# Degree-normalised graph convolution with bias, residual add and layer norm

A Trainium2 kernel in raw Bass, and a series of changes to it. Each change is traced through the code, then its result is given.

The row sweep loads each 128-row panel of `adj` in four quarters into `raw`, sums its rows for the degree, and builds that panel's `y` from `x`, `w_t` and `dis`; for group g it also transposes the first g chunks and multiplies them with `y` tiles already made, saving the result through `spill` to `partial`. The column sweep loads the remaining chunks already transposed, nine per turn for two panels, and finishes both panels with `add_up` and `normalise`. Each operand is split into a high and a low part: the scalar engine writes `hi`, the vector engine writes `lo`, and the tensor engine accumulates the products in the two banks of `prod`. The gpsimd engine computes the powers and stores the results, and the sync engine loads the matrix. Counting semaphores such as `hi_done`, `lo_done`, `chunk_used`, `prod_read` and `spill_out` order the engines.

## The reference

~~~python
import numpy as np
import jax
import jax.numpy as jnp
def _softmax(x, axis=-1):
    return jax.nn.softmax(x, axis=axis)
def _gelu(x):
    return jax.nn.gelu(x, approximate=True)
def _silu(x):
    return jax.nn.silu(x)
def _sigmoid(x):
    return jax.nn.sigmoid(x)
def _layernorm(x, axis=-1, eps=1e-05):
    m = jnp.mean(x, axis=axis, keepdims=True)
    v = jnp.var(x, axis=axis, keepdims=True)
    return (x - m) / jnp.sqrt(v + eps)
def _scatter_add(tgt, idx, src, axis=0):
    return tgt.at[idx].add(src)
def _segment_sum(src, seg, n):
    return jax.ops.segment_sum(src, seg, n)
kernel_name = 'mk_adj_resnorm_d1_adj_r2_5ab0a3'
def setup_inputs(seed: int=0):
    np.random.seed(seed)
    _w = jnp.asarray
    def _rec_inputs():
        import jax
        import jax.numpy as jnp
        _gk = jax.random.key(seed)
        x = -0.0002928 + 1 * jax.random.normal(jax.random.fold_in(_gk, 1), (8192, 256), jnp.float32)
        _a = jax.random.bernoulli(jax.random.fold_in(_gk, 2), 0.00195312, (8192, 8192))
        _a = jnp.logical_or(_a, jnp.swapaxes(_a, -1, -2))
        _a = jnp.logical_or(_a, jnp.eye(8192, dtype=bool))
        _af = _a.astype(jnp.float32)
        _af = _af * jax.random.uniform(jax.random.fold_in(_gk, 3), (8192, 8192), jnp.float32, 0.05, 1)
        adj = _af
        return (x, adj)
    x, adj = _rec_inputs()
    def _L0_gnn_setup():
        import jax, jax.numpy as jnp
        import numpy as np
        EPS = 1e-08
        key = jax.random.key(seed)
        k1, k2, k3, k4 = jax.random.split(key, 4)
        N, IN, OUT = (4096, 256, 256)
        x = jax.random.normal(k1, (N, IN), dtype=jnp.float32)
        adj = jax.random.uniform(k2, (N, N), dtype=jnp.float32)
        W = jax.random.normal(k3, (OUT, IN), dtype=jnp.float32) * (1.0 / np.sqrt(IN))
        b = jax.random.normal(k4, (OUT,), dtype=jnp.float32) * 0.01
        return {'x': x, 'adj': adj, 'W': W, 'b': b}
    _L0_gnn_all = _L0_gnn_setup()
    _L0_gnn_in = {k: v for k, v in _L0_gnn_all.items() if k in ('W', 'b')}
    del _L0_gnn_all
    return {'x': x, 'adj': adj, 'L0_gnn_W': _L0_gnn_in['W'], 'L0_gnn_b': _L0_gnn_in['b']}
def reference(x, adj, L0_gnn_W, L0_gnn_b):
    import jax
    import jax.numpy as jnp
    def _L0_gnn_ref(x, adj, W, b):
        import jax, jax.numpy as jnp
        import numpy as np
        EPS = 1e-08
        deg = adj.sum(axis=1)
        dis = (deg + EPS) ** (-0.5)
        a_norm = dis[:, None] * adj * dis[None, :]
        h = a_norm @ x
        return h @ W.T + b
    x = _layernorm(x + _L0_gnn_ref(x, adj, L0_gnn_W, L0_gnn_b), axis=-1)
    return x
_drawn_inputs = setup_inputs
def setup_inputs(seed=0):
    import zlib
    import numpy as np
    out = dict(_drawn_inputs(seed))
    spreads = {}
    factors = {'L0_gnn_b': 6.272}
    for name, (base, spread) in spreads.items():
        noise = np.random.default_rng([zlib.crc32(name.encode()), seed]).standard_normal(out[name].shape)
        drawn = base * np.exp(spread * noise) if base else spread * noise
        out[name] = jnp.asarray(drawn.astype(out[name].dtype))
    for name, factor in factors.items():
        out[name] = (out[name] * factor).astype(out[name].dtype)
    return out
~~~

## The kernel

This version passes the check below.

~~~python
import concourse.bass as bass
from concourse import mybir
from concourse.alu_op_type import AluOpType as ALU
from contextlib import ExitStack
F32 = mybir.dt.float32
F32R = mybir.dt.float32r
ACT = mybir.ActivationFunctionType
AX_X = mybir.AxisListType.X
P = 128
N = 8192
D = 256
Q = 32
PANELS = N // P
TILES = 8
CHUNKS = PANELS // TILES
GROUPS = CHUNKS
CW = TILES * P
QUARTERS = 4
QW = N // QUARTERS
QT = QW // P
ROWGROUPS = P // Q
RING = 3
DEG_EPS = 1e-8
NORM_EPS = 1e-5
FIRST_CHUNKS = TILES * sum(range(GROUPS))
FIRST_PANELS = PANELS - TILES
TURN = CHUNKS + 1
FOLD_AFTER = 0
SPREAD_AFTER, SAVE_AFTER, DEGREES_AFTER, Y_AFTER = 0, 1, 2, 5
def dve_sums(g):
    return (0, 2) if g <= 2 else (0,) if g == 3 else ()
def split_by(g, k):
    return -(-(k + 1) * g // QUARTERS)
def rows_base(g):
    return TILES * sum(range(g))
def cols_base(g):
    return FIRST_CHUNKS + TILES * TURN * g
def ring_slot(t, period):
    return 1 if period > 1 and period % RING == 1 and t == period - 1 else t % RING
def ring_distances():
    periods = [("rows", g, g) for g in range(1, GROUPS)] + [("cols", g, TURN) for g in range(GROUPS // 2)]
    used, n, found = {}, 0, {}
    for sweep, g, period in periods:
        least = [RING] * period
        for _ in range(TILES):
            for t in range(period):
                slot = ring_slot(t, period)
                least[t] = min(least[t], n - used.get(slot, -RING))
                used[slot] = n
                n += 1
        found[sweep, g] = least
    return found
def gnn_kernel(nc, adj_rows, adj_cols, x, x_t, w_t, bias, out, partial):
    x_panels = x.rearrange("(n p) d -> n p d", p=P)
    out_panels = out.rearrange("(n p) d -> n p d", p=P)
    ctx = ExitStack()
    with ctx:
        def sb(name, shape, dt=F32):
            return ctx.enter_context(nc.sbuf_tensor(name, shape, dt))
        def sem(name):
            return ctx.enter_context(nc.semaphore(name))
        raw = sb("raw", [P, QUARTERS, QW])
        tr = sb("tr", [P, 2, CW])
        hi = sb("hi", [P, RING, CW], F32R)
        lo = sb("lo", [P, RING, CW], F32R)
        y = sb("y", [P, PANELS, 2 * D], F32R)
        wt_sb = sb("wt_sb", [P, 2, D])
        xt_sb = sb("xt_sb", [P, 2, P])
        bias_sb = sb("bias_sb", [P, D])
        same_row = sb("same_row", [P, Q])
        minus_half = sb("minus_half", [P, 1])
        ones = sb("ones", [P, 1])
        sums = sb("sums", [P, 2, QUARTERS, ROWGROUPS])
        row_sum = sb("row_sum", [P, ROWGROUPS])
        spread = sb("spread", [P, ROWGROUPS, Q])
        deg_col = sb("deg_col", [P, 1])
        dis = sb("dis", [P, PANELS])
        spill = sb("spill", [P, D])
        raw_more = sb("raw_more", [P, CW])
        res = tr[:, 0, :].rearrange("p (i j d) -> p i j d", i=2, j=2)
        part = tr[:, 1, :].rearrange("p (i j d) -> p i j d", i=2, j=2)
        z = sb("z", [P, 2, D])
        stats = sb("stats", [P, 6])
        mean_var = sb("mean_var", [P, 2])
        var_eps = sb("var_eps", [P, 1])
        rstd = sb("rstd", [P, 1])
        prod = ctx.enter_context(nc.psum_tensor("prod", [P, 2, 2 * D], F32))
        y_ps = ctx.enter_context(nc.psum_tensor("y_ps", [P, 2 * D], F32))
        deg_ps = ctx.enter_context(nc.psum_tensor("deg_ps", [P, 2 * D], F32))
        unused = ctx.enter_context(nc.psum_tensor("unused", [P, ROWGROUPS, QW // ROWGROUPS], F32))
        rows_in = [sem(f"rows_in{k}") for k in range(QUARTERS)]
        cols_in = [sem(f"cols_in{k}") for k in range(TURN)]
        const_in = sem("const_in")
        xt_in = sem("xt_in")
        res_in = sem("res_in")
        consts_made = sem("consts_made")
        summed = [sem(f"summed{k}") for k in range(QUARTERS)]
        transposed = sem("transposed")
        hi_done = sem("hi_done")
        lo_done = sem("lo_done")
        chunk_used = sem("chunk_used")
        row_sum_done = sem("row_sum_done")
        spread_done = sem("spread_done")
        fold_done = sem("fold_done")
        deg_done = sem("deg_done")
        dis_done = sem("dis_done")
        y_ps_done = sem("y_ps_done")
        y_hi_done = sem("y_hi_done")
        y_done = sem("y_done")
        half_read = sem("half_read")
        prod_read = sem("prod_read")
        spill_out = sem("spill_out")
        res_done = sem("res_done")
        z_done = sem("z_done")
        stats_done = sem("stats_done")
        mean_var_done = sem("mean_var_done")
        var_done = sem("var_done")
        rstd_done = sem("rstd_done")
        out_done = sem("out_done")
        out_stored = [sem(f"out_stored{j}") for j in range(2)]
        block = ctx.enter_context(nc.Block())
        def wait_apart(eng, semaphore, count):
            eng.compute_val(count)
            eng.wait_ge(consts_made, 3 + ROWGROUPS)
            eng.wait_ge(semaphore, count)
        def raw_chunk(slot):
            return raw[:, slot // 2, slot % 2 * CW:(slot % 2 + 1) * CW] if slot < CHUNKS else raw_more[:, :]
        distances = ring_distances()
        def turn_chunk(g, t):
            return (0, g + t) if t < CHUNKS - g else (1, t - 1)
        def turn_panels(g, i):
            return g * TILES + i, (GROUPS - 1 - g) * TILES + i
        def res_loads(g, i):
            return (3 * TILES if g > 0 else 0) + max(g - 1, 0) * 4 * TILES + (4 if g > 0 else 3) * (i + 1)
        @block.sync
        def _(sp):
            def load_quarter(p, k):
                sp.dma_start(raw[:, k, :], adj_rows[p, k, :, :]).then_inc(rows_in[k], 16)
            def wait_quarter_used(g, p, q, k):
                wait_apart(sp, summed[k], p + 1)
                if g > 2 * k:
                    wait_apart(sp, transposed, rows_base(g) + q * g + min(g, 2 * k + 2))
            for k in range(QUARTERS):
                load_quarter(0, k)
            for g in range(GROUPS):
                last = g == GROUPS - 1
                with sp.Fori(0, TILES - 1 if last else TILES) as q:
                    p = g * TILES + q
                    for k in range(QUARTERS):
                        wait_quarter_used(g, p, q, k)
                        load_quarter(p + 1, k)
            def load_chunk(g, i, t):
                j, c = turn_chunk(g, t)
                sp.dma_start(raw_chunk(t), adj_cols[turn_panels(g, i)[j], c, :, :]).then_inc(cols_in[t], 16)
            def load_res(g, i):
                turn = g * TILES + i
                if not isinstance(turn, int) or turn > 0:
                    wait_apart(sp, res_in, 16 * res_loads(g, i - 1))
                if not isinstance(turn, int) or turn > 1:
                    wait_apart(sp, z_done, 2 * turn - 2)
                for j, p in enumerate(turn_panels(g, i)):
                    sp.dma_start(res[:, i % 2, j, :], x_panels[p, :, :]).then_inc(res_in, 16)
                    if g > 0 or j > 0:
                        sp.dma_start(part[:, i % 2, j, :], partial[p, :, :]).then_inc(res_in, 16)
            load_chunk(0, 0, TURN - 1)
            for t in range(CHUNKS):
                if t % 2 == 0:
                    wait_quarter_used(GROUPS - 1, PANELS - 1, TILES - 1, t // 2)
                load_chunk(0, 0, t)
            sp.wait_ge(lo_done, FIRST_CHUNKS)
            sp.wait_ge(spill_out, 16 * FIRST_PANELS)
            load_res(0, 0)
            def load_turn(g, i):
                for t in range(TURN):
                    wait_apart(sp, lo_done, cols_base(g) + (i - 1) * TURN + t + 1)
                    load_chunk(g, i, t)
                    if t == 2:
                        load_res(g, i)
            load_turn(0, 1)
            for g in range(GROUPS // 2):
                with sp.Fori(2 if g == 0 else 0, TILES) as i:
                    load_turn(g, i)
        @block.gpsimd
        def _(pool):
            pool.dma_start(wt_sb[:, :, :], w_t).then_inc(const_in, 16)
            pool.dma_start(bias_sb[:, :], bias).then_inc(const_in, 16)
            pool.dma_start(xt_sb[:, :, :], x_t[0, :, :, :]).then_inc(xt_in, 16)
            pool.memset(minus_half[:, :], -0.5).then_inc(consts_made, 1)
            pool.memset(ones[:, :], 1.0).then_inc(consts_made, 1)
            pool.memset(same_row[:, :], 0.0).then_inc(consts_made, 1)
            for a in range(ROWGROUPS):
                pool.wait_ge(consts_made, 3 + a)
                pool.affine_select(out=same_row[:, :], in_=same_row[:, :], compare_op=ALU.not_equal, fill=1.0,
                                   base=-Q * a, pattern=[[-1, Q]], channel_multiplier=1).then_inc(consts_made, 1)
            def powers(p):
                wait_apart(pool, deg_done, p + 1)
                pool.tensor_tensor(dis[:, bass.ds(p, 1)], deg_col[:, :], minus_half[:, :], ALU.pow)\
                    .then_inc(dis_done, 1)
            def store_partial(p):
                pool.wait_ge(prod_read, p - TILES + 1)
                pool.dma_start(partial[p, :, :], spill[:, :]).then_inc(spill_out, 16)
            def load_xt(p):
                pool.wait_ge(y_ps_done, p)
                pool.dma_start(xt_sb[:, :, :], x_t[p, :, :, :]).then_inc(xt_in, 16)
            with pool.Fori(1, TILES + 1) as p:
                powers(p - 1)
                load_xt(p)
            with pool.Fori(TILES + 1, PANELS) as p:
                powers(p - 1)
                load_xt(p)
                store_partial(p - 1)
            powers(PANELS - 1)
            store_partial(PANELS - 1)
            def add_bias(g, i):
                wait_apart(pool, res_in, 16 * res_loads(g, i))
                for j in range(2):
                    pool.tensor_tensor(res[:, i % 2, j, :], res[:, i % 2, j, :], bias_sb[:, :], ALU.add)\
                        .then_inc(res_done, 1)
            def finish(g, i):
                for j, p in enumerate(turn_panels(g, i)):
                    done = 2 * (g * TILES + i) + j + 1
                    pool.wait_ge(var_done, done)
                    pool.tensor_tensor(rstd[:, :], var_eps[:, :], minus_half[:, :], ALU.pow).then_inc(rstd_done, 1)
                    pool.wait_ge(out_done, done)
                    pool.dma_start(out_panels[p, :, :], z[:, j, :]).then_inc(out_stored[j], 16)
            for g in range(GROUPS // 2):
                with pool.Fori(0, TILES) as i:
                    add_bias(g, i)
                    finish(g, i)
            for j in range(2):
                pool.wait_ge(out_stored[j], 16 * PANELS // 2)
        @block.scalar
        def _(act):
            def sum_quarter(g, p, k):
                act.wait_ge(rows_in[k], 16 * (p + 1))
                before = [j for j in range(k) if j not in dve_sums(g)]
                if before:
                    act.wait_ge(summed[before[-1]], p + 1)
                elif not isinstance(p, int) or p > 0:
                    act.wait_ge(summed[QUARTERS - 1], p)
                for r in range(ROWGROUPS):
                    ins = act.activation(unused[:, r, :], raw[:, k, r * QW // ROWGROUPS:(r + 1) * QW // ROWGROUPS],
                                         ACT.Copy, accum_out=sums[:, p % 2, k, r:r + 1])
                ins.then_inc(summed[k], 1)
            def high_part(src, n, slot, distance):
                used = n - distance + 1
                if not isinstance(used, int) or used > 0:
                    act.wait_ge(chunk_used, used)
                act.activation(hi[:, slot, :], src, ACT.Copy).then_inc(hi_done, 1)
            def y_high(p):
                act.wait_ge(dis_done, p + 1)
                act.wait_ge(y_ps_done, p + 1)
                act.activation(y[:, p, 0:D], y_ps[:, 0:D], ACT.Copy, scale=dis[:, bass.ds(p, 1)])\
                    .then_inc(y_hi_done, 1)
            def rows_panel(g, q):
                p, n0 = g * TILES + q, rows_base(g) + q * g
                if not isinstance(p, int) or p > 1:
                    act.wait_ge(row_sum_done, p - 1)
                for k in range(QUARTERS):
                    if k not in dve_sums(g):
                        sum_quarter(g, p, k)
                    for c in range(split_by(g, k - 1), split_by(g, k)):
                        act.wait_ge(transposed, n0 + c + 1)
                        high_part(tr[:, c % 2, :], n0 + c, ring_slot(c, g), distances["rows", g][c])
                    if k == 2 and (not isinstance(p, int) or p > 0):
                        y_high(p - 1)
            for g in range(GROUPS):
                peeled = {0: 2, 1: 1}.get(g, 0)
                for q in range(peeled):
                    rows_panel(g, q)
                with act.Fori(peeled, TILES) as q:
                    rows_panel(g, q)
            def cols_turn(g, i):
                for t in range(TURN):
                    act.wait_ge(cols_in[t], 16 * (g * TILES + i + 1))
                    high_part(raw_chunk(t), cols_base(g) + i * TURN + t, ring_slot(t, TURN),
                              distances["cols", g][t])
                    if (g, t) == (0, 1) and isinstance(i, int):
                        y_high(PANELS - 1)
            cols_turn(0, 0)
            for g in range(GROUPS // 2):
                with act.Fori(1 if g == 0 else 0, TILES) as i:
                    cols_turn(g, i)
        @block.vector
        def _(dve):
            dve.wait_ge(consts_made, 3 + ROWGROUPS)
            def transpose(g, n0, c):
                split = n0 + c - 1 if c >= 2 else n0
                if not isinstance(split, int) or split > 0:
                    dve.wait_ge(lo_done, split)
                k, h = c // 2, c % 2 * TILES
                blocks = raw[:, k, :].rearrange("p (r t c) -> p t r c", r=ROWGROUPS, c=Q)[:, h:h + TILES]
                dve.transpose(tr[:, c % 2, :].rearrange("p (t r c) -> p t r c", t=TILES, c=Q), blocks)\
                    .then_inc(transposed, 1)
            def low_part(src, n, slot):
                dve.wait_ge(hi_done, n + 1)
                dve.tensor_tensor(lo[:, slot, :], src, hi[:, slot, :].bitcast(F32), ALU.subtract)\
                    .then_inc(lo_done, 1)
            def sum_quarter(p, k):
                dve.wait_ge(rows_in[k], 16 * (p + 1))
                dve.tensor_reduce(sums[:, p % 2, k, :], raw[:, k, :].rearrange("p (r c) -> p r c", r=ROWGROUPS),
                                  AX_X, ALU.add).then_inc(summed[k], 1)
            def spread_sums(p):
                for k in range(QUARTERS):
                    dve.wait_ge(summed[k], p + 1)
                dve.tensor_reduce(row_sum[:, :], sums[:, p % 2, :, :].rearrange("p k r -> p r k"), AX_X, ALU.add)\
                    .then_inc(row_sum_done, 1)
                dve.wait_ge(row_sum_done, p + 1)
                if not isinstance(p, int) or p > 0:
                    dve.wait_ge(fold_done, p)
                dve.tensor_tensor(spread[:, :, :], same_row[:, None, :].to_broadcast([P, ROWGROUPS, Q]),
                                  row_sum[:, :, None].to_broadcast([P, ROWGROUPS, Q]), ALU.mult)\
                    .then_inc(spread_done, 1)
            def degrees(p):
                dve.wait_ge(fold_done, p + 1)
                if not isinstance(p, int) or p > 0:
                    dve.wait_ge(dis_done, p)
                dve.tensor_scalar(deg_col[:, :], deg_ps[:, 0:1], DEG_EPS, None, ALU.add).then_inc(deg_done, 1)
            def y_low(p):
                dve.wait_ge(y_hi_done, p + 1)
                dve.scalar_tensor_tensor(out=y[:, p, D:2 * D], in0=y_ps[:, 0:D], scalar=dis[:, bass.ds(p, 1)],
                                         in1=y[:, p, 0:D].bitcast(F32), op0=ALU.mult, op1=ALU.subtract)\
                    .then_inc(y_done, 1)
            def save_partial(p, chunks):
                m = p - TILES
                dve.wait_ge(chunk_used, chunks)
                if not isinstance(m, int) or m > 0:
                    dve.wait_ge(spill_out, 16 * m)
                dve.tensor_copy(spill[:, :], prod[:, p % 2, D:2 * D]).then_inc(half_read, 1)
                dve.wait_ge(half_read, m + 1)
                dve.tensor_tensor(spill[:, :], prod[:, p % 2, 0:D], spill[:, :], ALU.add).then_inc(prod_read, 1)
            def rows_panel(g, q, with_last, with_partial):
                p, n0 = g * TILES + q, rows_base(g) + q * g
                def next_transpose(c):
                    if c % 2 == 0:
                        dve.wait_ge(rows_in[c // 2], 16 * (p + 1))
                    transpose(g, n0, c)
                if g > 0:
                    next_transpose(0)
                for c in range(max(g, 1)):
                    last = c >= g - 1
                    if c + 1 < g:
                        next_transpose(c + 1)
                    if g > 0:
                        low_part(tr[:, c % 2, :], n0 + c, ring_slot(c, g))
                    if with_last and c == SPREAD_AFTER:
                        spread_sums(p - 1)
                    if c == 0 and dve_sums(g):
                        sum_quarter(p, 0)
                    if with_partial and (c == SAVE_AFTER or last and c < SAVE_AFTER):
                        save_partial(p - 1, n0)
                    if with_last and (c == DEGREES_AFTER or last and c < DEGREES_AFTER):
                        degrees(p - 1)
                    if with_last and (c == Y_AFTER or last and c < Y_AFTER):
                        y_low(p - 1)
                    if last and 2 in dve_sums(g):
                        sum_quarter(p, 2)
            for g in range(GROUPS):
                peeled = 2 if g <= 1 else 0
                for q in range(peeled):
                    rows_panel(g, q, with_last=g + q > 0, with_partial=g * q > 0)
                with dve.Fori(peeled, TILES) as q:
                    rows_panel(g, q, with_last=True, with_partial=g > 0)
            spread_sums(PANELS - 1)
            def add_up(g, i, j):
                p, seq = turn_panels(g, i)[j], 2 * (g * TILES + i) + j
                m = FIRST_PANELS + seq
                chunks = cols_base(g) + i * TURN + (CHUNKS - g if j == 0 else TURN)
                ours = part[:, i % 2, j, :]
                dve.wait_ge(chunk_used, chunks)
                dve.wait_ge(res_done, seq + 1)
                if g > 0 or not isinstance(i, int) or i > 0:
                    dve.wait_ge(out_stored[j], 16 * (g * TILES + i))
                if g > 0 or j > 0:
                    dve.tensor_tensor(ours, prod[:, j, D:2 * D], ours, ALU.add).then_inc(half_read, 1)
                else:
                    dve.tensor_copy(ours, prod[:, j, D:2 * D]).then_inc(half_read, 1)
                dve.wait_ge(half_read, m + 1)
                dve.tensor_tensor(ours, prod[:, j, 0:D], ours, ALU.add).then_inc(prod_read, 1)
                dve.wait_ge(prod_read, m + 1)
                dve.scalar_tensor_tensor(out=z[:, j, :], in0=ours, scalar=dis[:, bass.ds(p, 1)],
                                         in1=res[:, i % 2, j, :], op0=ALU.mult, op1=ALU.add).then_inc(z_done, 1)
                wait_apart(dve, z_done, seq + 1)
                dve.bn_stats(stats[:, :], z[:, j, :]).then_inc(stats_done, 1)
                wait_apart(dve, stats_done, seq + 1)
                dve.bn_aggr(mean_var[:, :], stats[:, :]).then_inc(mean_var_done, 1)
                dve.wait_ge(mean_var_done, seq + 1)
                dve.tensor_scalar(var_eps[:, :], mean_var[:, 1:2], NORM_EPS, None, ALU.add).then_inc(var_done, 1)
            def normalise(g, i, j):
                dve.wait_ge(rstd_done, 2 * (g * TILES + i) + j + 1)
                dve.tensor_scalar(z[:, j, :], z[:, j, :], mean_var[:, 0:1], rstd[:, :], ALU.subtract, ALU.mult)\
                    .then_inc(out_done, 1)
            def finish(g, i, t, before):
                for (of_g, of_i), place in ((before, t + TURN), ((g, i), t)):
                    for j in range(2):
                        end = CHUNKS - of_g if j == 0 else TURN
                        if of_i is not None and place == end + 1:
                            add_up(of_g, of_i, j)
                        if of_i is not None and place == end + 2:
                            normalise(of_g, of_i, j)
            def cols_turn(g, i, before):
                for t in range(TURN):
                    low_part(raw_chunk(t), cols_base(g) + i * TURN + t, ring_slot(t, TURN))
                    finish(g, i, t, before)
                    if before[1] is None:
                        if t == 0:
                            degrees(PANELS - 1)
                        if t == 1:
                            save_partial(PANELS - 1, FIRST_CHUNKS)
                        if t == 3:
                            y_low(PANELS - 1)
            for g in range(GROUPS // 2):
                cols_turn(g, 0, (g - 1, TILES - 1) if g > 0 else (0, None))
                if g == 0:
                    cols_turn(0, 1, (0, 0))
                with dve.Fori(2 if g == 0 else 1, TILES) as i:
                    cols_turn(g, i, (g, i - 1))
            for j, step in ((1, add_up), (1, normalise)):
                step(GROUPS // 2 - 1, TILES - 1, j)
        @block.tensor
        def _(pe):
            def fold_sums(p):
                pe.wait_ge(spread_done, p + 1)
                if not isinstance(p, int) or p > 0:
                    pe.wait_ge(deg_done, p)
                pe.matmul(deg_ps[:, 0:1], spread[:, :, :].rearrange("p r c -> p (r c)"), ones[:, :],
                          start=True, stop=True).then_inc(fold_done, 1)
            def x_w(p):
                pe.wait_ge(xt_in, 16 * (p + 1))
                if not isinstance(p, int) or p > 0:
                    pe.wait_ge(y_done, p)
                for h in range(2):
                    ins = pe.matmul(y_ps[:, 0:D], xt_sb[:, h, :], wt_sb[:, h, :], start=h == 0, stop=h == 1)
                ins.then_inc(y_ps_done, 1)
            def multiply(bank, n, slot, c, first, last):
                pe.wait_ge(lo_done, n + 1)
                for t in range(TILES):
                    tile = c * TILES + t
                    cols = slice(t * P, (t + 1) * P)
                    def by_high(stop):
                        return pe.matmul(prod[:, bank, :], hi[:, slot, cols], y[:, tile, :],
                                         start=first and t == 0, stop=stop)
                    def by_low():
                        return pe.matmul(prod[:, bank, D:2 * D], lo[:, slot, cols], y[:, tile, 0:D],
                                         start=False, stop=False)
                    if t < TILES - 1:
                        by_high(False)
                        by_low()
                    else:
                        by_low()
                        by_high(last).then_inc(chunk_used, 1)
            def rows_panel(g, q, with_last):
                p, n0 = g * TILES + q, rows_base(g) + q * g
                m = p - TILES
                if with_last and g <= 1:
                    fold_sums(p - 1)
                    x_w(p - 1)
                if g > 0 and (not isinstance(m, int) or m > 1):
                    pe.wait_ge(prod_read, m - 1)
                for c in range(g):
                    if c == g - 1:
                        pe.wait_ge(y_done, TILES * g)
                    multiply(p % 2, n0 + c, ring_slot(c, g), c, c == 0, c == g - 1)
                    if g > 1 and c == FOLD_AFTER:
                        fold_sums(p - 1)
                        x_w(p - 1)
            pe.wait_ge(const_in, 32)
            for g in range(GROUPS):
                peeled = 2 if g <= 1 else 0
                for q in range(peeled):
                    rows_panel(g, q, with_last=g + q > 0)
                with pe.Fori(peeled, TILES) as q:
                    rows_panel(g, q, with_last=True)
            fold_sums(PANELS - 1)
            x_w(PANELS - 1)
            for g in range(GROUPS // 2):
                with pe.Fori(0, TILES) as i:
                    for t in range(TURN):
                        j, c = turn_chunk(g, t)
                        if t in (0, CHUNKS - g):
                            pe.wait_ge(prod_read, FIRST_PANELS + 2 * (g * TILES + i) + j - 1)
                        if c == CHUNKS - 1:
                            pe.wait_ge(y_done, PANELS)
                        multiply(j, cols_base(g) + i * TURN + t, ring_slot(t, TURN), c,
                                 t in (0, CHUNKS - g), c == CHUNKS - 1)
def kernel(x, adj, L0_gnn_W, L0_gnn_b):
    import numpy as _np
    import concourse.bacc as _bacc
    from concourse import mybir as _mybir
    from concourse.bass_utils import run_bass_kernel_spmd as _run
    x, adj, w, b = (_np.asarray(a) for a in (x, adj, L0_gnn_W, L0_gnn_b))
    arrays = {
        "adj_rows": _np.ascontiguousarray(
            adj.reshape(PANELS, ROWGROUPS, Q, QUARTERS, QT, ROWGROUPS, Q).transpose(0, 3, 5, 2, 1, 4, 6)
        ).reshape(PANELS, QUARTERS, P, QW),
        "adj_cols": _np.ascontiguousarray(
            adj.reshape(PANELS, P, CHUNKS, TILES, P).transpose(0, 2, 4, 3, 1)
        ).reshape(PANELS, CHUNKS, P, CW),
        "x": _np.ascontiguousarray(x),
        "x_t": _np.ascontiguousarray(x.reshape(PANELS, P, 2, P).transpose(0, 3, 2, 1)),
        "w_t": _np.ascontiguousarray(w.reshape(D, 2, P).transpose(2, 1, 0)),
        "bias": _np.ascontiguousarray(_np.broadcast_to(b, (P, D))),
    }
    nc = _bacc.Bacc("TRN2", target_bir_lowering=False, num_devices=1)
    f32 = _mybir.dt.float32
    ins = {k: nc.dram_tensor(k, a.shape, f32, kind="ExternalInput").ap() for k, a in arrays.items()}
    out = nc.dram_tensor("out", (N, D), f32, kind="ExternalOutput").ap()
    partial = nc.dram_tensor("partial", (PANELS, P, D), f32).ap()
    gnn_kernel(nc, out=out, partial=partial, **ins)
    r = _run(nc, [arrays], core_ids=[0])
    return r.results[0]["out"]
~~~

## The check

Each version is built for the chip and then run in the instruction-level simulator with its race detector on. The run must end, and the outputs must be finite and agree with the reference within bounds. A version can fail by a data race (a PSUM bank conflict among them), a semaphore race, a deadlock, NaN or inf, wrong values, a read of memory that it has not written, or a refusal by the build. The simulator fills memory that was never written with NaN and refuses most reads of bytes that still belong to an earlier tile.

## Change 1, to the kernel above

~~~diff
--- before.py
+++ after.py
@@ -26,11 +26,7 @@
 FIRST_PANELS = PANELS - TILES
 TURN = CHUNKS + 1
 FOLD_AFTER = 0
-SPREAD_AFTER, SAVE_AFTER, DEGREES_AFTER, Y_AFTER = 0, 1, 2, 5
-def dve_sums(g):
-    return (0, 2) if g <= 2 else (0,) if g == 3 else ()
-def split_by(g, k):
-    return -(-(k + 1) * g // QUARTERS)
+SPREAD_AFTER, SAVE_AFTER, DEGREES_AFTER, Y_AFTER = 0, 1, 3, 5
 def rows_base(g):
     return TILES * sum(range(g))
 def cols_base(g):
@@ -231,11 +227,10 @@
                 pool.wait_ge(out_stored[j], 16 * PANELS // 2)
         @block.scalar
         def _(act):
-            def sum_quarter(g, p, k):
+            def sum_quarter(p, k):
                 act.wait_ge(rows_in[k], 16 * (p + 1))
-                before = [j for j in range(k) if j not in dve_sums(g)]
-                if before:
-                    act.wait_ge(summed[before[-1]], p + 1)
+                if k > 0:
+                    act.wait_ge(summed[k - 1], p + 1)
                 elif not isinstance(p, int) or p > 0:
                     act.wait_ge(summed[QUARTERS - 1], p)
                 for r in range(ROWGROUPS):
@@ -257,9 +252,8 @@
                 if not isinstance(p, int) or p > 1:
                     act.wait_ge(row_sum_done, p - 1)
                 for k in range(QUARTERS):
-                    if k not in dve_sums(g):
-                        sum_quarter(g, p, k)
-                    for c in range(split_by(g, k - 1), split_by(g, k)):
+                    sum_quarter(p, k)
+                    for c in range(2 * k, min(g, 2 * k + 2)):
                         act.wait_ge(transposed, n0 + c + 1)
                         high_part(tr[:, c % 2, :], n0 + c, ring_slot(c, g), distances["rows", g][c])
                     if k == 2 and (not isinstance(p, int) or p > 0):
@@ -296,10 +290,6 @@
                 dve.wait_ge(hi_done, n + 1)
                 dve.tensor_tensor(lo[:, slot, :], src, hi[:, slot, :].bitcast(F32), ALU.subtract)\
                     .then_inc(lo_done, 1)
-            def sum_quarter(p, k):
-                dve.wait_ge(rows_in[k], 16 * (p + 1))
-                dve.tensor_reduce(sums[:, p % 2, k, :], raw[:, k, :].rearrange("p (r c) -> p r c", r=ROWGROUPS),
-                                  AX_X, ALU.add).then_inc(summed[k], 1)
             def spread_sums(p):
                 for k in range(QUARTERS):
                     dve.wait_ge(summed[k], p + 1)
@@ -345,16 +335,12 @@
                         low_part(tr[:, c % 2, :], n0 + c, ring_slot(c, g))
                     if with_last and c == SPREAD_AFTER:
                         spread_sums(p - 1)
-                    if c == 0 and dve_sums(g):
-                        sum_quarter(p, 0)
                     if with_partial and (c == SAVE_AFTER or last and c < SAVE_AFTER):
                         save_partial(p - 1, n0)
                     if with_last and (c == DEGREES_AFTER or last and c < DEGREES_AFTER):
                         degrees(p - 1)
                     if with_last and (c == Y_AFTER or last and c < Y_AFTER):
                         y_low(p - 1)
-                    if last and 2 in dve_sums(g):
-                        sum_quarter(p, 2)
             for g in range(GROUPS):
                 peeled = 2 if g <= 1 else 0
                 for q in range(peeled):
@@ -362,6 +348,9 @@
                 with dve.Fori(peeled, TILES) as q:
                     rows_panel(g, q, with_last=True, with_partial=g > 0)
             spread_sums(PANELS - 1)
+            degrees(PANELS - 1)
+            y_low(PANELS - 1)
+            save_partial(PANELS - 1, FIRST_CHUNKS)
             def add_up(g, i, j):
                 p, seq = turn_panels(g, i)[j], 2 * (g * TILES + i) + j
                 m = FIRST_PANELS + seq
@@ -390,33 +379,27 @@
                 dve.wait_ge(rstd_done, 2 * (g * TILES + i) + j + 1)
                 dve.tensor_scalar(z[:, j, :], z[:, j, :], mean_var[:, 0:1], rstd[:, :], ALU.subtract, ALU.mult)\
                     .then_inc(out_done, 1)
-            def finish(g, i, t, before):
-                for (of_g, of_i), place in ((before, t + TURN), ((g, i), t)):
-                    for j in range(2):
-                        end = CHUNKS - of_g if j == 0 else TURN
-                        if of_i is not None and place == end + 1:
-                            add_up(of_g, of_i, j)
-                        if of_i is not None and place == end + 2:
-                            normalise(of_g, of_i, j)
-            def cols_turn(g, i, before):
+            def cols_turn(g, i, with_last):
                 for t in range(TURN):
                     low_part(raw_chunk(t), cols_base(g) + i * TURN + t, ring_slot(t, TURN))
-                    finish(g, i, t, before)
-                    if before[1] is None:
-                        if t == 0:
-                            degrees(PANELS - 1)
-                        if t == 1:
-                            save_partial(PANELS - 1, FIRST_CHUNKS)
-                        if t == 3:
-                            y_low(PANELS - 1)
+                    for j in range(2):
+                        end = CHUNKS - g if j == 0 else TURN
+                        for place, step in ((end + 1, add_up), (end + 2, normalise)):
+                            if place == t:
+                                step(g, i, j)
+                            elif place - TURN == t and with_last:
+                                step(g, i - 1, j)
             for g in range(GROUPS // 2):
-                cols_turn(g, 0, (g - 1, TILES - 1) if g > 0 else (0, None))
+                cols_turn(g, 0, False)
                 if g == 0:
-                    cols_turn(0, 1, (0, 0))
+                    cols_turn(0, 1, True)
                 with dve.Fori(2 if g == 0 else 1, TILES) as i:
-                    cols_turn(g, i, (g, i - 1))
-            for j, step in ((1, add_up), (1, normalise)):
-                step(GROUPS // 2 - 1, TILES - 1, j)
+                    cols_turn(g, i, True)
+                for j in range(2):
+                    end = CHUNKS - g if j == 0 else TURN
+                    for place, step in ((end + 1, add_up), (end + 2, normalise)):
+                        if place >= TURN:
+                            step(g, TILES - 1, j)
         @block.tensor
         def _(pe):
             def fold_sums(p):
~~~

This change gives all four quarter sums to the scalar engine, regroups its `high_part` calls two chunks per quarter, moves `degrees` later, and runs the last panel's `degrees`, `y_low`, `save_partial` and each group's leftover steps before later `low_part` calls. Two things are to be checked: whether `y_low(PANELS - 1)` can get `y_hi_done` before any column `low_part`, and whether each `normalise` precedes the next `add_up` overwriting `mean_var`.

`y_low(PANELS - 1)` waits for `y_hi_done` at 64, which `y_high(PANELS - 1)` gives inside `cols_turn(0, 0)`, behind `high_part` for chunks 224 and 225. Those two wait for `cols_in[0]` and `cols_in[1]` at 16 and for `chunk_used` at 222 and 224, none of which needs more than row work. `y_high` also waits for `dis_done` and `y_ps_done` at 64. These follow from `degrees(PANELS - 1)`, issued before `y_low`, and from `fold_sums(PANELS - 1)` and `x_w(PANELS - 1)`, issued before the tensor engine's column loop. No wait on this path counts a column `low_part`, so 64 is reached.

The places are `end + 1` and `end + 2`. For g = 0 they are 9, 10 and 10, 11: the next turn runs `add_up` 0 at t = 0, `normalise` 0 then `add_up` 1 at t = 1, and `normalise` 1 at t = 2. For g = 1 they are 8, 9 and 10, 11; for g = 2 and 3, j = 0 ends inside its own turn. The trailing loop runs places from 9 up, j = 0 first. Every `normalise` is queued before the next `bn_aggr`, and that `bn_aggr` stands behind a wait for `stats_done` from its own `bn_stats`, also queued after the `normalise`; the Trainium skill's page "PSUM — Partial Sum Buffer" calls the vector queue strict FIFO, so this count shows the `normalise` finished too.

Verdict: it passes the check.

Result: the version passed the check.

## Change 2, on top of change 1

~~~diff
--- before.py
+++ after.py
@@ -27,6 +27,10 @@
 TURN = CHUNKS + 1
 FOLD_AFTER = 0
 SPREAD_AFTER, SAVE_AFTER, DEGREES_AFTER, Y_AFTER = 0, 1, 3, 5
+def dve_sums(g):
+    return (0, 2) if g <= 2 else (0,) if g == 3 else ()
+def split_by(g, k):
+    return -(-(k + 1) * g // QUARTERS)
 def rows_base(g):
     return TILES * sum(range(g))
 def cols_base(g):
@@ -264,17 +268,13 @@
                     rows_panel(g, q)
                 with act.Fori(peeled, TILES) as q:
                     rows_panel(g, q)
-            def cols_turn(g, i):
-                for t in range(TURN):
-                    act.wait_ge(cols_in[t], 16 * (g * TILES + i + 1))
-                    high_part(raw_chunk(t), cols_base(g) + i * TURN + t, ring_slot(t, TURN),
-                              distances["cols", g][t])
-                    if (g, t) == (0, 1) and isinstance(i, int):
-                        y_high(PANELS - 1)
-            cols_turn(0, 0)
+            y_high(PANELS - 1)
             for g in range(GROUPS // 2):
-                with act.Fori(1 if g == 0 else 0, TILES) as i:
-                    cols_turn(g, i)
+                with act.Fori(0, TILES) as i:
+                    for t in range(TURN):
+                        act.wait_ge(cols_in[t], 16 * (g * TILES + i + 1))
+                        high_part(raw_chunk(t), cols_base(g) + i * TURN + t, ring_slot(t, TURN),
+                                  distances["cols", g][t])
         @block.vector
         def _(dve):
             dve.wait_ge(consts_made, 3 + ROWGROUPS)
~~~

This change moves the scalar engine's `y_high(PANELS - 1)` ahead of all column turns, folds the peeled first turn into the loop, and restores the helpers `dve_sums` and `split_by`. Two things are to be checked: whether `dis_done` and `y_ps_done` reach `PANELS` without any column `high_part` having run, and whether the loop from turn 0 keeps the `cols_in` and `chunk_used` counts right.

The moved `y_high(PANELS - 1)` waits for `dis_done` and `y_ps_done` at 64. The 64th `dis_done` comes from `powers(PANELS - 1)`, which waits for `deg_done` at 64. `degrees(PANELS - 1)` stands right after `spread_sums(PANELS - 1)`, ahead of every column `low_part`, and needs `fold_done` at 64. `fold_sums(PANELS - 1)` and `x_w(PANELS - 1)` stand ahead of the tensor engine's column loop and need `spread_done` 64, `deg_done` 63, `xt_in` 1024 and `y_done` 63. The last signals this path takes from the scalar engine, `summed[3]` at 64, `hi_done` at 224 and `y_hi_done` at 63, are issued in row panel 63. Both counts reach 64 with no column `high_part` run.

In the loop, turn 0 waits for `cols_in[t]` at 16, and the sync engine loads each t once per turn, so turn i finds i + 1 loads. `high_part` gets n = 224 + t in turn 0. Slot 1 was last used by chunk 223, so `distances` holds 3, 2, 3 for t = 0, 1, 2, the least over all eight turns. The waits are `chunk_used` at 222, 224, 224, each positive and emitted for a loop variable too. The helpers `dve_sums` and `split_by` have no caller.

Verdict: it passes the check.

Result: the version passed the check.

## Change 3, on top of change 2

~~~diff
--- before.py
+++ after.py
@@ -27,10 +27,6 @@
 TURN = CHUNKS + 1
 FOLD_AFTER = 0
 SPREAD_AFTER, SAVE_AFTER, DEGREES_AFTER, Y_AFTER = 0, 1, 3, 5
-def dve_sums(g):
-    return (0, 2) if g <= 2 else (0,) if g == 3 else ()
-def split_by(g, k):
-    return -(-(k + 1) * g // QUARTERS)
 def rows_base(g):
     return TILES * sum(range(g))
 def cols_base(g):
@@ -379,27 +375,33 @@
                 dve.wait_ge(rstd_done, 2 * (g * TILES + i) + j + 1)
                 dve.tensor_scalar(z[:, j, :], z[:, j, :], mean_var[:, 0:1], rstd[:, :], ALU.subtract, ALU.mult)\
                     .then_inc(out_done, 1)
-            def cols_turn(g, i, with_last):
+            def finish(g, i, t, before):
+                for (of_g, of_i), place in ((before, t + TURN), ((g, i), t)):
+                    for j in range(2):
+                        end = CHUNKS - of_g if j == 0 else TURN
+                        if of_i is not None and place == end + 1:
+                            add_up(of_g, of_i, j)
+                        if of_i is not None and place == end + 2:
+                            normalise(of_g, of_i, j)
+            def cols_turn(g, i, before):
                 for t in range(TURN):
                     low_part(raw_chunk(t), cols_base(g) + i * TURN + t, ring_slot(t, TURN))
-                    for j in range(2):
-                        end = CHUNKS - g if j == 0 else TURN
-                        for place, step in ((end + 1, add_up), (end + 2, normalise)):
-                            if place == t:
-                                step(g, i, j)
-                            elif place - TURN == t and with_last:
-                                step(g, i - 1, j)
+                    finish(g, i, t, before)
+                    if before[1] is None:
+                        if t == 0:
+                            degrees(PANELS - 1)
+                        if t == 1:
+                            save_partial(PANELS - 1, FIRST_CHUNKS)
+                        if t == 3:
+                            y_low(PANELS - 1)
             for g in range(GROUPS // 2):
-                cols_turn(g, 0, False)
+                cols_turn(g, 0, (g - 1, TILES - 1) if g > 0 else (0, None))
                 if g == 0:
-                    cols_turn(0, 1, True)
+                    cols_turn(0, 1, (0, 0))
                 with dve.Fori(2 if g == 0 else 1, TILES) as i:
-                    cols_turn(g, i, True)
-                for j in range(2):
-                    end = CHUNKS - g if j == 0 else TURN
-                    for place, step in ((end + 1, add_up), (end + 2, normalise)):
-                        if place >= TURN:
-                            step(g, TILES - 1, j)
+                    cols_turn(g, i, (g, i - 1))
+            for j, step in ((1, add_up), (1, normalise)):
+                step(GROUPS // 2 - 1, TILES - 1, j)
         @block.tensor
         def _(pe):
             def fold_sums(p):
~~~

This change drops two helpers, carries leftover `add_up` and `normalise` steps into the next group's first turn, and puts `degrees`, `save_partial` and `y_low` for the last panel inside the first column turn. Two things are to be checked: whether `half_read` and `prod_read` still rise once per saved or added panel, and whether every write of `spill` follows the store that reads its previous contents.

The version it starts from calls `save_partial(PANELS - 1, FIRST_CHUNKS)` after `spread_sums(PANELS - 1)`, and the diff keeps that line. The row loops save panels 8 to 62, 55 in all, so this call takes `half_read` and `prod_read` to 56. The branch `if before[1] is None:` calls it again at t = 1 of the first turn, taking both to 57. The counts no longer hold: in turn 1 the tensor engine's wait for `prod_read` at 57, meant for `add_up(0, 0, 0)`, is met by the duplicate.

That fault lies in turn 1; `spill` breaks in turn 0. After the first call, `store_partial(PANELS - 1)` passes `prod_read` at 56 and starts a DMA that reads `spill` and takes `spill_out` from 880 to 896. The second call has m = 55 again, so `dve.wait_ge(spill_out, 16 * m)` asks for 880, reached before that store began. The waits between, on `hi_done`, `fold_done`, `dis_done` and `chunk_used`, count no store. The second `tensor_copy` therefore overwrites `spill` with half of the sum while the store is free to be reading it.

Verdict: it fails with a data race.

Result: the version failed with a data race.

~~~text
RaceCondition: Single-core race (core 0)
WRITE(spill) without proper synchronization with prior op READ(spill) that updates spill_out to 896, but this WRITE only waited on spill_out >= 880. The prior op is SDMA packets on SWDGE queue 0 (qPoolDynamic) engines 0,1,2,3,4,5,6,7,8,9,10,11,12,13,14,15 (#121 on engine 0).
Prior Instruction I-1165 :  PL DMACopy wait:S[prod_read]>=56 out=[dt.float32@partial_set+2064384:[[256, 128], [1, 256]]] in=[dt.float32@spill_set:[[256, 128], [1, 256]]] queue=qPoolDynamic mode=Copy oob_is_err=True cce_op=AluOpType.bypass single_packet=False ant_dge_precooked=False  update:S[spill_out]+=16
Current Instruction I-3952 : DVE TensorCopy wait:S[spill_out]>=880 out=[dt.float32@spill_set:[[256, 128], [1, 256]]] in=[dt.float32@prod_set+768:[[1024, 128], [1, 256]]]  update:S[half_read]++1
~~~
